# A change to a kernel

A Trainium2 kernel in raw Bass. Each change is traced through the code before it is run; then its result is given, and at the end why.

## The inputs

The reference program's inputs, by name, type and shape:

~~~text
L0_attn_x: float32 [4, 512, 256]
L0_attn_W_K: float32 [16, 128, 256]
L0_attn_W_Q: float32 [16, 128, 256]
L0_attn_W_V: float32 [16, 128, 256]
L0_attn_W_O: float32 [256, 2048]
L0_ffn_down_w: float32 [256, 128]
L0_ffn_down_b: float32 [128]
L0_ffn_up_w: float32 [128, 256]
L0_ffn_up_b: float32 [256]
L0_ffn_router_w: float32 [256, 8]
L0_ffn_router_b: float32 [8]
L0_ffn_shared_w1: float32 [128, 128]
L0_ffn_shared_b1: float32 [128]
L0_ffn_shared_w2: float32 [128, 128]
L0_ffn_shared_b2: float32 [128]
L0_ffn_core_w: float32 [256, 256]
L0_ffn_core_b: float32 [256]
L0_ffn_e0_w1: float32 [128, 128]
L0_ffn_e0_b1: float32 [128]
L0_ffn_e0_w2: float32 [128, 128]
L0_ffn_e0_b2: float32 [128]
L0_ffn_e1_w1: float32 [128, 256]
L0_ffn_e1_b1: float32 [256]
L0_ffn_e1_w2: float32 [256, 128]
L0_ffn_e1_b2: float32 [128]
L0_ffn_e2_w1: float32 [128, 384]
L0_ffn_e2_b1: float32 [384]
L0_ffn_e2_w2: float32 [384, 128]
L0_ffn_e2_b2: float32 [128]
L0_ffn_e3_w1: float32 [128, 512]
L0_ffn_e3_b1: float32 [512]
L0_ffn_e3_w2: float32 [512, 128]
L0_ffn_e3_b2: float32 [128]
L0_ffn_e4_w1: float32 [128, 128]
L0_ffn_e4_b1: float32 [128]
L0_ffn_e4_w2: float32 [128, 128]
L0_ffn_e4_b2: float32 [128]
L0_ffn_e5_w1: float32 [128, 256]
L0_ffn_e5_b1: float32 [256]
L0_ffn_e5_w2: float32 [256, 128]
L0_ffn_e5_b2: float32 [128]
L0_ffn_e6_w1: float32 [128, 384]
L0_ffn_e6_b1: float32 [384]
L0_ffn_e6_w2: float32 [384, 128]
L0_ffn_e6_b2: float32 [128]
L0_ffn_e7_w1: float32 [128, 512]
L0_ffn_e7_b1: float32 [512]
L0_ffn_e7_w2: float32 [512, 128]
L0_ffn_e7_b2: float32 [128]
L0_c: float32 [4, 256]
L0_wmod: float32 [256, 1536]
~~~

## The kernel

This version passes the check below. Parts that the changes do not touch are left out, as marked.

~~~python
from contextlib import ExitStack
import concourse.bass as bass
from concourse import mybir
F32 = mybir.dt.float32
F32R = mybir.dt.float32r
U32 = mybir.dt.uint32
ALU = mybir.AluOpType
ACT = mybir.ActivationFunctionType
AX = mybir.AxisListType
B, S, D, H, DH = 4, 512, 256, 16, 128
NU = B * H
NG = 4
HID = [128, 256, 384, 512, 128, 256, 384, 512]
NC = sum(HID) // 128
ORDER = [3, 2, 0, 1, 4, 5, 6, 7]
PLACE = [n for n, e in enumerate(ORDER) for _ in range(HID[e] // 128)]
LAG = 4
FIRST_ACC = 6
ONE_PIECE = range(13, 55)
EULER = 2.718281828459045
WARM = 60, 16, 12
INV = 1.0 / float(DH) ** 0.5
BIG = 3.0e38
F_W1, F_DOWN, F_CORE, F_SH1, F_SH2, F_UP, F_RT = 0, 2560, 2816, 3328, 3456, 3584, 3840
F_END = 3856
W2_END = NC * 128
C_ID, C_MASK, C_EXM, C_IOTA, C_COST, C_RB, C_ONE, C_END = 0, 128, 640, 800, 808, 816, 824, 832
B_DOWN, B_SH1, B_B1, B_SH2, B_END = 0, 1, 2, 22, 23
P_OFF = [0, 128, 384, 768]
S_AT = [(1, 0), (2, 256), (1, 128), (0, 0)]
S_ORDER = [(1, [0, 2]), (0, [3]), (2, [1])]
T_BLK = [(0, 4), (4, 3), (8, 2), (7, 1)]
def unit(u):
    return u // 16, (u % 16) // 4, u % 4
def attention_plan():
    pre, mid, post = {}, {}, {}
    fill = {}
    def put(where, i, *events):
        where.setdefault(i, []).extend(events)
    put(post, 0, ("ms",))
    for b in (1, 2, 3):
# ... lines 42 to 46 left out
        fill[i] = [[("st", b, 0)], [("st", b, 1)], [("st", b, 2)], [("st", b, 3)]]
        fill[i + 1] = [[("nm", b, 0)], [("nm", b, 1)]]
        put(mid, (i + 2, 0), ("h", b, 0))
        put(mid, (i + 2, 1), ("h", b, 1))
    for n in range(4, 16):
        put(pre, 16 * (n // 4 - 1) + 5 + 2 * (n % 4), ("wh", n))
    for n in range(16, 20):
        put(pre, 34 + n, ("wh", n))
    for b in range(2):
        fill[54 + 4 * b] = [[("st", B + b, k)] for k in range(4)]
        fill[55 + 4 * b] = [[("nm", B + b, 0)], [("nm", B + b, 1)]]
        put(mid, (56 + 4 * b, 0), ("h2", b, 0))
        put(mid, (56 + 4 * b, 1), ("h2", b, 1))
    put(post, 60, ("wh", 20))
    plan = [("mod0",)] + [("st", 0, k) for k in range(4)] + [
        ("silu",), ("nb", 0), ("nm", 0, 0), ("nm", 0, 1), ("mod",), ("wh", 0), ("ld", 2),
        ("h", 0, 0), ("h", 0, 1), ("wh", 1), ("ld", 3),
        ("q", 0), ("st", 1, 0), ("st", 1, 1), ("k", 0), ("wh", 2), ("ob",), ("ld", 4), ("S", 0), ("st", 1, 2), ("st", 1, 3),
        ("q", 1), ("ri", 0), ("k", 1), ("norm", 0), ("nb", 1), ("ty", 0), ("v", 0, 0), ("nm", 1, 0), ("nm", 1, 1),
        ("tr", 0), ("S", 1), ("q", 2), ("k", 2), ("ri", 1), ("norm", 1), ("ty", 1), ("v", 0, 1), ("pt", 0), ("mg",),
        ("wh", 3), ("mh",), ("tr", 1)]
    loads = {0: [5]}
    for i, events in pre.items():
        for ev in events:
            if ev[0] == "wh":
                loads.setdefault(i + 1, []).append(ev[1] + 2)
    for i in range(NU - 3):
        steps = list(fill.get(i, []))
        def add(*events):
            for ev in events:
                plan.append(ev)
                if steps and ev[0] in ("S", "q", "wo", "z", "v"):
                    plan.extend(steps.pop(0))
        add(("S", i + 2))
        add(*mid.get((i, 0), []))
        add(("q", i + 3), ("k", i + 3), ("ri", i + 2), ("norm", i + 2))
        if i >= 2:
            add(("wo", i // 2 - 1, i % 2))
        add(("ty", i + 2))
        add(*mid.get((i, 1), []))
        add(("v", i // 2 + 1, i % 2), ("pt", i + 1))
        add(*(ev for ev in pre.get(i, []) if ev[0] != "wh"))
        add(("z", i), *(ev for ev in pre.get(i, []) if ev[0] == "wh"), ("tr", i + 2))
        plan += [("ld", n) for n in loads.get(i, [])]
        plan += [ev for group in steps for ev in group]
        plan += post.get(i, [])
    u = NU - 1
    plan += [("S", u), ("wo", u // 2 - 2, 1), ("v", u // 2, 1), ("ex", u), ("ri", u), ("r", 0), ("rs", 0, 1),
             ("rs", 0, 2), ("pt", u - 1), ("ra", 0), ("wx", u // 2 - 2, 1), ("b1",)] + [("rs", 0, k) for k in range(3, 10)] + [
             ("dn", 0), ("z", u - 2)]
    return plan + [("norm", u), ("ty", u), ("tr", u), ("z", u - 1), ("ld", 22)]
def ffn_plan():
    last = NU // 2 - 1
    at = {}
    def put(t, j, *events):
        at.setdefault((t, j), []).extend(events)
    def router(b, steps, weights):
        first, exps, rest = steps
        put(*first, ("r", b))
        put(first[0], first[1] + 1, ("rs", b, 1), ("rs", b, 2))
        for c in range(4):
            put(exps[0], exps[1] + c, ("rp", b, c))
        for k, j in enumerate(rest[1], 3):
            put(rest[0], j, ("rs", b, k))
        put(*weights, ("wt", b))
    put(0, 0, ("wh", 21), ("rs", 0, 10), ("rs", 0, 11), ("rs", 0, 12))
    put(0, 1, ("wo", last - 1, 0), ("rs", 0, 13), ("rs", 0, 14))
    put(0, 2, ("wo", last - 1, 1))
    put(0, 3, ("pt", NU - 1))
    put(0, 4, ("wx", last - 1, 1), ("wh", 22))
    put(0, 6, ("wt", 0), ("wl", 0), ("wl", 1), ("wl", 2), ("st", 6, 0), ("st", 6, 1), ("d0", 0))
    put(0, 7, ("z", NU - 1), ("st", 6, 2), ("st", 6, 3), ("d0", 1))
    put(0, 8, ("nb", 6), ("d0", 2))
    put(0, 9, ("wo", last, 0), ("nm", 6, 0))
    put(0, 10, ("wo", last, 1), ("wl", 3), ("nm", 6, 1))
    put(0, 11, ("dn", 1))
    put(0, 12, ("h2", 2, 0))
    put(0, 14, ("h2", 2, 1), ("st", 7, 0))
    put(0, 15, ("st", 7, 1), ("st", 7, 2))
    put(0, 16, ("st", 7, 3), ("dta", 0))
# ... lines 127 to 147 left out
    for t in range(1, B):
        first = t == 1
        put(t, 0, ("xb", t - 1))
        if not first:
            put(t, 3, ("D", t))
        put(t, 7 if first else 6, ("o", t - 1))
# ... lines 154 to 161 left out
    chunks = B * (NC + 1)
    plan, later = [], []
    for n in range(chunks + LAG + 1):
        m = n - LAG
        if 0 <= m < chunks and EXP_OF(m) != EXP_OF(m + 1) and EXP_OF(m) != (0, 1) or m == FIRST_ACC:
            t, e = EXP_OF(m) if m != FIRST_ACC else (0, 1)
            plan.append(("acc", t, e))
            if e and 8 * t + e + 3 < 8 * B:
                later.append(8 * t + e + 3)
        while later and ("wt", later[0] // 8) in plan and ("wl", 3) in plan:
            plan.append(("wl", later.pop(0)))
        if n < chunks:
            plan.append(("w1", n))
        if LAG <= n < chunks + LAG:
            plan.append(("w2", m))
        plan += at.get(divmod(n, NC + 1), [])
    plan += [("ug", B - 1, 0), ("ug", B - 1, 1), ("o", B - 1), ("up", B - 1, 0), ("up", B - 1, 1)]
    return plan
def EXP_OF(n):
    t, j = divmod(n, NC + 1)
    return t, (0 if j == 0 else 1 + PLACE[j - 1])
MISC = {"h": True, "q": True, "k": True, "v": True, "z": True, "wo": False, "h2": True, "r": False,
        "dn": True, "up": False, "wt": False, "D": False, "mg": False, "ms": False, "dt": False}
BY_V = (0, 1, 22)
CAST_BY_POOL = (1, 21)
ACT_NM = ((0, 1), (1, 0), (1, 1), (6, 0), (6, 1), (7, 0), (7, 1))
NB_AT = {0: 1, 1: 2, 6: 3, 7: 4}
OWN = [("acc", B - 1, 8)]
def build(nc, x, ct, wmod, wat, wfa, wfb, cst, bcol, b2, ub, cb, out, scr, scw):
    attention = attention_plan()
    plan = attention + ffn_plan()
    use, rd, last_of, bank_no, used_before = {}, {}, {}, {}, {}
    for n, ev in enumerate(plan):
        if ev[0] in MISC:
            use[ev] = len(use)
            free = range(5 if n < len(attention) else 2)
# ... lines 198 to 200 left out
            if MISC[ev[0]]:
                rd[ev] = len(rd)
    accs = [ev for ev in plan if ev[0] in ("acc",)]
    acc_no = {ev[1:]: n for n, ev in enumerate(accs)}
    last_chunk = {}
    first_chunk = {}
# ... lines 207 to 209 left out
    with ExitStack() as ctx:
        def sb(name, cols, dt=F32, parts=128):
            return ctx.enter_context(nc.sbuf_tensor(name, [parts, cols], dt))
        def sem(name):
            return ctx.enter_context(nc.semaphore(name))
        hh, hl = sb("hh", 4096, F32R), sb("hl", 4096, F32R)
        W = [sb("W0", 8192, F32R), sb("W1", 8192, F32R)]
        X = sb("X", 4096)
# ... lines 218 to 221 left out
        gab = sb("gab", 1024 + 1280)
        bc = sb("bc", B_END)
        bx, rows_r = sb("bx", 128, parts=48), sb("rows", 1024, F32R, parts=96)
        oub = sb("oub", 256)
        modt = sb("modt", 32)
# ... lines 227 to 230 left out
        nb = sb("nb", 4)
# ... lines 232 to 238 left out
        Dz = sb("Dz", 128, mybir.dt.bfloat16)
        Dm = sb("Dm", 128, F32R, parts=96)
        g0z = sb("g0z", 320, F32R)
        with ExitStack() as att:
            def sa(name, cols, dt=F32):
                return att.enter_context(nc.sbuf_tensor(name, [128, cols], dt))
            qk = sa("qk", 2048, F32R)
            PB = sa("PB", 1280)
# ... lines 247 to 261 left out
        PS = [ctx.enter_context(nc.psum_tensor(f"S{n}", [128, 512], F32)) for n in range(3)]
        PT = [ctx.enter_context(nc.psum_tensor(f"T{n}", [128, 512], F32)) for n in range(2)]
        M = [ctx.enter_context(nc.psum_tensor(f"M{n}", [128, 512], F32)) for n in range(3)]
        HID_AT = PS + M[2:]
# ... lines 266 to 269 left out
        s_xh, s_nb = sem("s_xh"), sem("s_nb")
        s_ct, s_wm, s_wm2, s_c, s_b, s_bc, s_g, s_gb = (sem(n) for n in ("s_ct", "s_wm", "s_wm2", "s_c", "s_b", "s_bc", "s_g", "s_gb"))
        s_st = [sem("s_st0"), sem("s_st1")]
        s_wh, s_wl, s_wd, s_w1 = sem("s_wh"), sem("s_wl"), sem("s_wd"), sem("s_w1")
        s_sil, s_mod, s_mc, s_gr, s_gd = (sem(n) for n in ("s_sil", "s_mod", "s_mc", "s_gr", "s_gd"))
        mf, mh, me = sem("mf"), sem("mh"), sem("me")
        s_S, s_M, s_E, s_ty = (sem(n) for n in ("s_S", "s_M", "s_E", "s_ty"))
        s_pt = [sem("s_pt0"), sem("s_pt1")]
# ... lines 278 to 293 left out
        s_fin, s_out = sem("s_fin"), sem("s_out")
        def bank(ev):
            return (M + PT)[bank_no[ev]]
        def hi_done(eng, n):
            if n in CAST_BY_POOL:
                eng.wait_ge(s_w1, 1 + CAST_BY_POOL.index(n))
            else:
                eng.wait_ge(s_wh, n + (n == 0) - (n > CAST_BY_POOL[1]))
        def lo_done(eng, n):
            if n in BY_V:
                eng.wait_ge(s_wd, 1 + BY_V.index(n))
            else:
                eng.wait_ge(s_wl, n - 1)
        def hT(b, k):
            s = slice(b * 1024 + k * 512, b * 1024 + k * 512 + 512)
            return hh[:, s], hl[:, s]
        def hTc(b, k, c):
            s = slice(b * 1024 + k * 512 + c * 128, b * 1024 + k * 512 + c * 128 + 128)
            return hh[:, s], hl[:, s]
        def wt(slot, at, n):
            return W[slot][:, at:at + n], W[slot][:, 4096 + at:4096 + at + n]
        def v_at(p, c2):
            s = slice(512 * c2, 512 + 256 * c2)
            return vh[p % 2][:, s], vl[p % 2][:, s]
        def z_half(u, c2):
            e = u % 2
            return 2 * e + c2 if u // 2 % 2 == 0 else e + 2 * c2
        def zs(u):
            if u == NU - 2:
                both = ur[:, 1024:2048].rearrange("p (s a n) -> p s a n", s=2, a=2)
                return both[:, :, 0], both[:, :, 1]
            n, m = z_half(u, 0), z_half(u, 1)
            both = zt[:].rearrange("p (s a n) -> p s a n", s=4, a=2)[:, n:m + 1:m - n]
            return both[:, :, 0], both[:, :, 1]
        def zc(u, c2, c):
            if u == NU - 2:
                o = 1024 + c2 * 512 + 128 * c
                return ur[:, o:o + 128], ur[:, o + 256:o + 384]
            o = z_half(u, c2) * 512 + 128 * c
            return zt[:, o:o + 128], zt[:, o + 256:o + 384]
        def P_blocks(i, j0, n):
            a = P_OFF[i] + 128 * j0
            return PB[:, a:a + 128 * n].rearrange("p (j s c) -> p j c s", s=32, c=4)
        def Y_blocks(k, n):
            return Yt.rearrange("p (c k r) -> p k c r", c=4, k=10)[:, k:k + 3 * n - 2:3]
        def pt_part(t, c):
            return t[:].rearrange("p (b n) -> p b n", b=4)[:, :, 0:224] if c == 0 else \
                t[:].rearrange("p (b n) -> p b n", b=4)[:, :, 256:320]
        def pt_block(t, j):
            k, n = T_BLK[j]
            return t[:].rearrange("p (b k r) -> p k b r", b=4, k=10)[:, k:k + n]
        def u_at(t):
            o = (t % 2) * 1024
            return ur[:, o:o + 512], ur[:, o + 512:o + 1024]
        def gx_at(t, k):
            o = (t % 2) * 1024 + k * 512
            return gxh[:, o:o + 512], gxl[:, o:o + 512]
        def acc_at(t):
            return stage[:, 1024 + (t % 2) * 512:1536 + (t % 2) * 512]
        first_block = {"q": rt[:, 0:128], "k": rt[:, 128:256]}
        def Gs(n):
            k = (n + 2) % 5
            if k == 4:
                return G4h[:], G4l[:]
            return Gr[:, k * 1024:k * 1024 + 512], Gr[:, k * 1024 + 512:k * 1024 + 1024]
        def wb_at(i):
            o = (i % 4 > 1) * 512
            return (gab if i % 4 in (0, 3) else tmp)[:, o:o + 512]
        def wT(t):
            return rows_r[0:96, (t % 2) * 512:512 + (t % 2) * 512]
        def wF(t):
            return fb[0:8, 0:512]
        def xn_at(ev):
            return stage[:, 0:1024] if ev[:2] in (("h2", 2), ("h2", 3)) else tmp[:]
        def lane(pair, a, n):
            return pair[0][:, a:a + n], pair[1][:, a:a + n]
        def piece(n):
            if n < 16:
                return wat[n // 4][:, (n % 4) * 1024:(n % 4) * 1024 + 1024], (n // 4) % 2, (n % 4) * 1024, 1024
            if n < 20:
                a = (n - 16) * 1024
                w = min(1024, F_END - a)
                return wfa[:, a:a + w], 0, a, w
            a = (n - 20) * 1024
            w = min(1024, W2_END - a)
            return wfb[:, a:a + w], 1, a, w
        def piece_after(n):
            if n < 8:
                return None
            if n < 20:
                return ("wo", 8 * (n // 4) - 9, 1)
            return (("q", NU - 1), ("k", NU - 1), ("v", NU // 2 - 1, 1))[n - 20]
        tmp_read = [use[("h", b, 1)] + 1 for b in range(B)] + [use[("h2", b, 1)] + 1 for b in range(B)]
        def rt_done(b, k):
            return 15 * b + k + 1 if b < 2 else 32 + k if k else 29 + b
        block = ctx.enter_context(nc.Block())
        @block.sync
        def _(sp):
            def load(n):
                src, _, _, w = piece(n)
                sp.dma_start(stage[:, (n % 2) * 1024:(n % 2) * 1024 + w], src).then_inc(s_st[n % 2], 16)
            def load_x(b):
                sp.dma_start(X[:, b * 1024:b * 1024 + 1024], x[:, b * 1024:b * 1024 + 1024]).then_inc(s_x[b], 16)
# ... lines 397 to 405 left out
            for ev in plan:
# ... lines 407 to 418 left out
                elif ev[0] == "wl":
# ... lines 420 to 423 left out
                    elif i < 3:
                        sp.wait_ge(mf, use[("h2", 1, 1)] + 1)
                    else:
                        sp.wait_ge(s_ac, acc_no[divmod(i - 4, 8)[0], (i - 4) % 8 + 1] + 1)
                    row = i // 8 * 8 + ORDER[i % 8]
                    sp.dma_start(wb_at(i), scw[row:row + 1, :].broadcast_to([128, 512])).then_inc(s_wb[i % 4], 16)
                elif ev[0] == "tr":
                    u = ev[1]
                    sp.wait_ge(s_ty, u + 1)
# ... lines 433 to 437 left out
                elif ev == ("z", NU - 1):
                    sp.wait_ge(s_gd, 32)
                    sp.wait_ge(s_pt[1], 64 * (NU // 2))
                    flat = scr[1].rearrange("(o b) n -> o (b n)", o=1)
                    sp.dma_start(gab[:, 1024:2048], flat.broadcast_to([128, 1024])).then_inc(s_gb, 16)
                elif ev[0] == "up" and (ev[2] == 1 or ev[1] == B - 1):
                    _, t, c = ev
                    sp.wait_ge(s_fin, 2 * t + c + 1)
                    s = slice(t * 1024 + 512 * c * (t == B - 1), t * 1024 + 512 * (c + 1))
                    sp.dma_start(out[:, s], X[:, s]).then_inc(s_out, 16)
            sp.wait_ge(s_out, 16 * (B + 1))
        @block.gpsimd
        def _(pool):
            pool.memset(rs[:, 12:16], -0.5).then_inc(s_mh, 1)
            pool.memset(ebase[:], float(EULER)).then_inc(s_mh, 1)
            pool.dma_start(bc[:], bcol).then_inc(s_bc, 16)
            pool.memset(bx[:], 0).then_inc(s_mh, 1)
            pool.wait_ge(s_mh, 3)
            pool.dma_start(bx[0:8, :], b2).then_inc(s_b, 16)
            pool.dma_start(oub[:], ub.broadcast_to([128, 256])).then_inc(s_b, 16)
            pool.dma_start(gab[:, 0:256], cb.broadcast_to([128, 256])).then_inc(s_b, 16)
            ln_no = 0
            for ev in plan:
                if ev[0] == "st" and ev[2] == 3:
                    if ln_no == 0:
                        pool.wait_ge(s_mh, 2)
                    pool.wait_ge(s_ve, ln_no + 1)
                    pool.tensor_tensor(rs[:, 4:8], rs[:, 0:4], rs[:, 12:16], ALU.pow).then_inc(s_r0, 1)
                    ln_no += 1
                if ev[0] == "mg":
                    rg, g1, g2 = fb[0:4, 0:512], gab[0:4, 0:512], gab[0:4, 512:1024]
                    pool.wait_ge(s_ob, 2)
                    pool.wait_ge(me, use[ev] + 1)
                    pool.tensor_scalar(g2, rg, 0.0, 0.5, ALU.is_ge, ALU.subtract).then_inc(s_gr, 1)
                    pool.wait_ge(s_gr, 1)
                    pool.tensor_tensor(g1, rg, g2, ALU.mult).then_inc(s_gr, 1)
# ... lines 474 to 478 left out
                    for n in range(2):
                        pool.dma_start(scr[n], fb[0:4, 256 * n:256 * n + 256]).then_inc(s_gd, 16)
                if ev[0] == "mh":
                    pool.wait_ge(s_gd, 32)
                    flat = scr[0].rearrange("(o b) n -> o (b n)", o=1)
                    pool.dma_start(gab[:, 0:1024], flat.broadcast_to([128, 1024])).then_inc(s_g, 16)
                if ev[0] == "acc" and ev[2] > 0 and ev not in OWN:
                    _, t, e = ev
                    i = 8 * t + e - 1
                    pool.wait_ge(s_ac, acc_no[(t, e)] + 1)
                    pool.wait_ge(s_pa, i) if i else None
                    pool.tensor_tensor(acc_at(t), acc_at(t), prod[:, (i % 2) * 512:(i % 2) * 512 + 512],
                                       ALU.add).then_inc(s_pa, 1)
                if ev[0] == "rp" or ev[0] == "rs" and ev[2] == 9:
                    pool.wait_ge(s_rt, rt_done(ev[1], 2 if ev[0] == "rp" else 9))
                    if ev[0] == "rp":
                        w, dst, src = 8, rt[:, 64 + 8 * ev[2]:72 + 8 * ev[2]], rt[:, 32 + 8 * ev[2]:40 + 8 * ev[2]]
                    elif ev[1] < 2:
                        w, dst, src = 4, rt[:, 168:172], rt[:, 160:164]
                    else:
                        w, dst, src = 8, rt2[:, 272:280], rt2[:, 264:272]
                    pool.tensor_tensor(dst, ebase[:, 0:w], src, ALU.pow).then_inc(s_le, 1)
                if ev[0] == "wh" and ev[1] in CAST_BY_POOL:
                    n = ev[1]
                    _, slot, a, w = piece(n)
                    pool.wait_ge(s_st[1], 16 * (n // 2 + 1))
                    if piece_after(n):
                        pool.wait_ge(mf, use[piece_after(n)] + 1)
                    pool.tensor_copy(wt(slot, a, w)[0], stage[:, 1024:1024 + w]).then_inc(s_w1, 1)
                if ev[0] == "wh" and ev[1] not in BY_V:
                    n = ev[1]
                    _, slot, a, w = piece(n)
                    hi, lo = wt(slot, a, w)
                    hi_done(pool, n)
                    pool.tensor_tensor(lo, stage[:, (n % 2) * 1024:(n % 2) * 1024 + w], hi.bitcast(F32),
                                       ALU.subtract).then_inc(s_wl, 1)
                if ev[0] == "wx" or ev[0] == "wo" and ("wx",) + ev[1:] not in plan:
                    _, p, c2 = ev
                    a = unit(2 * p)[1] * 1024 + c2 * 512
                    pool.wait_ge(me, use[("wo", p, c2)] + 1)
                    if p:
                        pool.wait_ge(s_y, 2 * p + c2 - 1)
# ... lines 521 to 527 left out
                if ev[0] == "pt":
                    u = ev[1]
                    hi, lo = pth[u % 2], ptl[u % 2]
                    for c in range(0 if u == NU - 2 else 2):
                        pool.wait_ge(s_ph, 2 * u + c + 1)
                        pool.tensor_tensor(pt_part(lo, c), pt_part(lo, c).bitcast(F32), pt_part(hi, c).bitcast(F32),
                                           ALU.subtract).then_inc(s_pl, 1)
                if ev[0] == "hs":
                    _, t, k = ev
                    pool.wait_ge(me, use[("h2", t, 1)] + 1)
                    pool.wait_ge(mf, use[("h2", 3, 1)] + 1)
                    a, l = hT(t, k)
                    pool.wait_ge(s_xg, 2 * t + k)
                    pool.tensor_tensor(stage[:, 0:512], a.bitcast(F32), l.bitcast(F32), ALU.add).then_inc(s_hs, 1)
                if ev[0] == "xb":
                    t = ev[1]
                    g = gab[:, 1024 + t * 256:1280 + t * 256]
                    if t:
                        pool.wait_ge(s_xb, 2 * t)
                    pool.wait_ge(s_xn, 2 * (B + t) + 2)
                    pool.wait_ge(s_gb, 16)
                    pool.tensor_tensor(gob[:], oub[:], g, ALU.mult).then_inc(s_xb, 1)
                    pool.wait_ge(s_xb, 2 * t + 1)
                    y = X[:, t * 1024:t * 1024 + 1024].rearrange("p (a n) -> p a n", a=4)
                    gg = gob[:].rearrange("p (a n) -> p a n", a=1)
                    pool.tensor_tensor(y, y, gg.broadcast_to([128, 4, 256]), ALU.add).then_inc(s_xb, 1)
                if ev[0] == "up" and ev[1] < B - 1:
                    _, t, c = ev
# ... lines 556 to 560 left out
        def _(act):
            act.dma_start(sil[:, 0:8], ct).then_inc(s_ct, 16)
            def exps(u, ns):
                for n in ns:
                    bk, chunks = S_ORDER[n]
                    act.wait_ge(s_M, 3 * u + n + 1)
                    if u > 0 and n == 0:
                        act.wait_ge(s_ty, u)
                    for i in chunks:
                        w = 128 * (i + 1)
                        a = S_AT[i][1]
                        ins = act.activation(PB[:, P_OFF[i]:P_OFF[i] + w], PS[bk][:, a:a + w], ACT.Exp,
                                             bias=nb[:, i:i + 1], scale=-1.0, accum_out=sm[:, i:i + 1])
                    ins.then_inc(s_E, 1)
            for ev in plan:
# ... lines 576 to 579 left out
                elif kind == "b1":
                    act.wait_ge(s_bc, 16)
                    act.activation(g0[:, 0:20], bc[:, B_B1:B_B1 + 20], ACT.Gelu).then_inc(s_g0, 1)
                elif kind == "wh" and ev[1] not in CAST_BY_POOL:
                    n = ev[1]
                    _, slot, a, w = piece(n)
# ... lines 586 to 588 left out
                    act.copy(wt(slot, a, w)[0], stage[:, (n % 2) * 1024:(n % 2) * 1024 + w]).then_inc(s_wh, 1)
                elif kind == "nm" and ev[1:] in ACT_NM:
                    _, n, k = ev
                    b = n % B
                    dst = stage if n >= 6 else tmp
                    act.wait_ge(s_nb, NB_AT[n])
                    if n == 6:
                        act.wait_ge(s_wd, 1 + BY_V.index(22))
                    elif n and k == 0:
                        act.wait_ge(mf, tmp_read[n - 1])
                    for c in (2 * k, 2 * k + 1):
                        s = slice(b * 1024 + 256 * c, b * 1024 + 256 * c + 256)
                        ins = act.activation(dst[:, 256 * c:256 * c + 256], X[:, s], ACT.Identity,
                                             bias=rs[:, 8 + c:9 + c], scale=rs[:, 4 + c:5 + c])
                    ins.then_inc(s_xn, 1)
                elif kind in ("h", "h2"):
                    _, b, k = ev
                    o = 0 if kind == "h" else 16
                    act.wait_ge(mf, use[ev] + 1)
                    if use[ev] == 0:
                        act.wait_ge(s_mc, 1)
                    bias = modt[:, o + 4 * k + b:o + 4 * k + b + 1]
                    scale = modt[:, o + 8 + 4 * k + b:o + 9 + 4 * k + b]
                    act.activation(hT(b, k)[0], bank(ev)[:], ACT.Identity, bias=bias, scale=scale).then_inc(mh, 1)
                    act.activation(bank(ev)[:], bank(ev)[:], ACT.Identity, bias=bias, scale=scale).then_inc(s_v, 1)
                elif kind == "norm":
                    u = ev[1]
                    act.wait_ge(s_ri, u + 1)
                    for i in (1, 0, 2, 3):
                        p = PB[:, P_OFF[i]:P_OFF[i] + 128 * (i + 1)]
                        act.activation(p, p, ACT.Copy, scale=ri[:, i:i + 1]).then_inc(s_P3, 1)
                elif kind in ("q", "k", "v", "z"):
                    act.wait_ge(mf, use[ev] + 1)
# ... lines 622 to 627 left out
                    else:
                        dst = zs(ev[1])[0]
                    src = bank(ev)[:].rearrange("p (s n) -> p s n", s=2) if kind == "z" else bank(ev)[:]
                    if kind == "v" and ev[2] == 1:
                        act.copy(v3[ev[1] % 2][:], bank(ev)[:, 256:512])
                        src = bank(ev)[:, 0:256]
                    act.copy(dst, src).then_inc(mh, 1)
                    if kind == "q" and ev[1] >= 2:
                        exps(ev[1] - 1, [0, 1])
                    if kind == "k" and ev[1] >= 2:
                        exps(ev[1] - 1, [2])
                elif kind == "ex" or ev == ("S", 0):
                    exps(ev[1], [0, 1, 2])
                elif kind == "ra":
# ... lines 642 to 650 left out
                elif kind == "dn":
                    t = ev[1]
                    act.wait_ge(mf, use[ev] + 1)
                    if t:
                        act.wait_ge(me, use[("dn", t - 1)] + 1)
                    act.activation(u_at(t)[0], bank(ev)[:], ACT.Gelu,
                                   bias=bc[:, B_DOWN:B_DOWN + 1]).then_inc(mh, 1)
                    act.activation(bank(ev)[:], bank(ev)[:], ACT.Gelu,
                                   bias=bc[:, B_DOWN:B_DOWN + 1]).then_inc(s_v, 1)
                elif kind == "gx":
# ... lines 661 to 673 left out
                    act.wait_ge(s_f1, n + 1)
                    act.activation(Gs(n)[0], HID_AT[n % 4][:], ACT.Gelu, bias=bias).then_inc(s_gh, 1)
                    act.activation(HID_AT[n % 4][:], HID_AT[n % 4][:], ACT.Gelu, bias=bias).then_inc(s_v, 1)
        @block.tensor
        def _(pe):
            def mm3(o, lhs, rhs, start, stop, **kw):
                pe.matmul(o, lhs[0], rhs[0], start=start, stop=False, **kw)
                pe.matmul(o, lhs[0], rhs[1], start=False, stop=False, **kw)
                return pe.matmul(o, lhs[1], rhs[0], start=False, stop=stop, **kw)
            pe.wait_ge(s_z, 1)
            def warm(n):
                for _ in range(n):
                    pe.matmul(PT[0][:, 0:128], Dz[:], Dz[:], start=True, stop=True)
            warm(WARM[0])
            ln_no = 0
            for ev in plan:
                kind = ev[0]
                if kind in MISC:
                    m = use[ev]
                    o = bank(ev)
                    if used_before[ev] and kind != "dt":
                        pe.wait_ge(me, use[used_before[ev]] + 1)
                if kind == "mod":
                    pe.wait_ge(s_wm, 16)
                    pe.wait_ge(s_sil, 2)
                    wm = PB[:, 0:1024].rearrange("p (k n) -> p k n", k=2)
                    sl = sil[:, 16:24].rearrange("p (k n) -> p k n", k=2)
                    for n in range(4):
                        for k in range(2):
                            ins = pe.matmul(PS[0][:, 4 * n:4 * n + 4], wm[:, k, 128 * n:128 * n + 128], sl[:, k, :],
                                            start=(k == 0), stop=(k == 1))
                    ins.then_inc(s_mod, 1)
                    warm(WARM[1])
                elif kind == "mg":
                    pe.wait_ge(s_wm2, 16)
                    wm = X[:, 2048:4096].rearrange("p (k n) -> p k n", k=2)
                    for k in range(2):
                        ins = pe.matmul(o[0:4, :], sl[:, k, :], wm[:, k, 0:512], start=(k == 0), stop=(k == 1))
                    ins.then_inc(mf, 1)
                elif kind == "ms":
                    for n in range(4):
                        for k in range(2):
                            ins = pe.matmul(o[:, 4 * n:4 * n + 4], wm[:, k, 512 + 128 * n:640 + 128 * n],
                                            sl[:, k, :], start=(k == 0), stop=(k == 1))
                    ins.then_inc(mf, 1)
                elif kind in ("h", "h2"):
                    _, b, k = ev
                    if k == 0:
                        pe.wait_ge(s_xn, 2 * ln_no + 2)
                        ln_no += 1
                    if m == 0:
                        pe.wait_ge(s_id, 16)
                    for c in range(4):
                        ins = pe.transpose(o[:, 128 * c:128 * c + 128],
                                           xn_at(ev)[:, 256 * c + 128 * k:256 * c + 128 * k + 128], ident)
                    ins.then_inc(mf, 1)
                    if ev == ("h", 0, 1):
                        warm(WARM[2])
                elif kind in ("q", "k"):
                    g, b, h = unit(ev[1])
                    if h == 0:
                        pe.wait_ge(me, use[("h", b, 0)] + 1)
                        pc = 4 * g + (kind == "k")
                        lo_done(pe, pc)
                    a = (kind == "k") * 1024 + h * 128
                    for k in range(2):
                        if k and h == 0:
                            pe.wait_ge(me, use[("h", b, 1)] + 1)
                        ins = mm3(o[:], wt(g % 2, a + 512 * k, 128), hT(b, k), k == 0, k == 1)
                    ins.then_inc(mf, 1)
                elif kind == "v":
                    _, p, c2 = ev
                    g, b, h = unit(2 * p)
                    lo_done(pe, 4 * g + 2)
                    for c in range(2):
                        for k in range(2):
                            ins = mm3(o[:, 256 * c:256 * c + 256], hTc(b, k, 2 * c2 + c),
                                      wt(g % 2, 2048 + 512 * k + 128 * h, 256), k == 0, k == 1)
                    ins.then_inc(mf, 1)
                elif kind == "S":
                    u = ev[1]
                    pe.wait_ge(me, use[("k", u)] + 1)
                    if u == 0:
                        pe.wait_ge(s_mc, 1)
                    if u in ONE_PIECE:
                        pe.wait_ge(s_q0, 2 * ONE_PIECE.index(u) + 2)
                    q = (qk[:, 0:512], qk[:, 512:1024])
                    kk = (qk[:, 1024:1536], qk[:, 1536:2048])
                    for n, (bk, chunks) in enumerate(S_ORDER):
                        if u > 0:
                            pe.wait_ge(s_E, 3 * u - 3 + n + 1)
                        for i in chunks:
                            a, w = S_AT[i][1], 128 * (i + 1)
                            if i == 0 and u in ONE_PIECE:
                                pe.matmul(PS[bk][:, a:a + w], first_block["q"], first_block["k"], start=True, stop=True)
                            else:
                                ins = mm3(PS[bk][:, a:a + w], lane(q, 128 * i, 128), lane(kk, 0, w), True, True)
                        ins.then_inc(s_S, 1)
                elif kind == "z":
# ... lines 773 to 800 left out
                elif kind == "r":
                    b = ev[1]
                    lo_done(pe, 19)
                    pe.wait_ge(me, use[("h2", b, 1)] + 1)
                    both = W[0][:].rearrange("p (a n) -> p a n", a=2)
                    for c in range(4):
# ... lines 807 to 812 left out
                elif kind == "dn":
                    t = ev[1]
                    lo_done(pe, 19)
                    pe.wait_ge(me, use[("h2", t, 1)] + 1)
                    for k in range(2):
                        ins = mm3(o[:], wt(0, F_DOWN + 128 * k, 128), hT(t, k), k == 0, k == 1)
                    ins.then_inc(mf, 1)
                elif kind == "w1":
# ... lines 821 to 830 left out
                    a = F_SH1 if j == 0 else F_W1 + 128 * (j - 1)
                    mm3(HID_AT[n % 4][:], wt(0, a, 128), u_at(t), True, True).then_inc(s_f1, 1)
                elif kind == "w2":
                    n = ev[1]
                    t, j = divmod(n, NC + 1)
                    X_ = acc_no[EXP_OF(n)]
# ... lines 837 to 858 left out
                elif kind == "dt":
                    pe.wait_ge(s_dc, 1)
                    pe.matmul(o[0:8, 256:384], cc[0:48, C_ONE:C_ONE + 8], bx[:], start=True, stop=True).then_inc(mf, 1)
                elif kind == "wt":
                    t = ev[1]
# ... lines 864 to 868 left out
                elif kind == "D":
                    t = ev[1]
                    pe.wait_ge(me, use[("wt", t)] + 1)
                    pe.wait_ge(me, use[("dt",)] + 1)
                    pe.matmul(o[:], Dm[:], wT(t), start=True, stop=True).then_inc(mf, 1)
                elif kind == "ug":
                    _, t, c2 = ev
# ... lines 876 to 895 left out
        def _(v):
            chain = [0]
            s_l = ctx.enter_context(nc.semaphore("s_l"))
            def link(ins):
                chain[0] += 1
                ins.then_inc(s_l, 1)
                v.wait_ge(s_l, chain[0])
            def bcast(ap, shape):
                return ap.broadcast_to(shape)
            def weights(b):
                w4 = wg[:, 32 * b:32 * b + 32].rearrange("p (c a n) -> p c a n", c=4, a=1)
                o4 = wgw[:, 0:384].rearrange("p (c a n) -> p c a n", c=4, a=3)
                if b:
                    v.wait_ge(mf, use[("wt", b - 1)] + 1)
                link(v.tensor_copy(o4[:, :, 0:2, 0:8], w4.broadcast_to([128, 4, 2, 8])))
                return v.tensor_tensor(o4[:, :, 2:3, 0:8], w4, o4[:, :, 0:1, 0:8].bitcast(F32), ALU.subtract)
            def router(ev, b, k):
# ... lines 913 to 925 left out
                def per(ap):
                    return bcast(ap.rearrange("p (a n) -> p a n", n=1), [128, n, 8])
# ... lines 928 to 960 left out
                if k == 10:
                    v.wait_ge(s_le, (1, 6, 7)[b])
                    return v.tensor_scalar(ga_, ee, 1.0, None, ALU.add)
                if k == 11:
                    return v.reciprocal(ga_, ga_)
# ... lines 966 to 974 left out
                return weights(b)
            def silu():
                v.wait_ge(s_ct, 16)
                v.wait_ge(s_sil, 1)
                link(v.tensor_scalar(sil[:, 16:24], sil[:, 8:16], 1.0, None, ALU.add))
                link(v.reciprocal(sil[:, 16:24], sil[:, 16:24]))
                v.tensor_tensor(sil[:, 16:24], sil[:, 16:24], sil[:, 0:8], ALU.mult).then_inc(s_sil, 1)
            xv = 0
            for ev in plan:
                kind = ev[0]
                if kind == "mod0":
                    v.memset(Dz[:], 0).then_inc(s_z, 1)
                elif kind == "mod":
                    v.wait_ge(s_mod, 1)
                    v.tensor_copy(modt[:, 0:8], PS[0][:, 0:8])
                    v.tensor_scalar(modt[:, 8:16], PS[0][:, 8:16], 1.0, None, ALU.add).then_inc(s_mc, 1)
                elif kind == "ob":
                    v.wait_ge(s_b, 48)
                    v.wait_ge(s_bc, 16)
                    v.tensor_tensor(oub[:], oub[:], gab[:, 0:256], ALU.add).then_inc(s_ob, 1)
                    v.tensor_scalar(bc[:, B_SH2:B_SH2 + 1], bc[:, B_SH2:B_SH2 + 1], 0.1, None, ALU.mult).then_inc(s_ob, 1)
                elif kind == "mg":
                    v.wait_ge(mf, use[ev] + 1)
                    v.tensor_copy(fb[0:4, 0:512], bank(ev)[0:4, :]).then_inc(me, 1)
                elif kind == "ms":
                    v.wait_ge(mf, use[ev] + 1)
                    v.tensor_copy(modt[:, 16:24], bank(ev)[:, 0:8])
                    v.tensor_scalar(modt[:, 24:32], bank(ev)[:, 8:16], 1.0, None, ALU.add).then_inc(me, 1)
                elif kind == "wh" and ev[1] in BY_V:
                    n = ev[1]
                    _, slot, a, w = piece(n)
                    hi, lo = wt(slot, a, w)
                    hi_done(v, n)
                    v.tensor_tensor(lo, stage[:, (n % 2) * 1024:(n % 2) * 1024 + w], hi.bitcast(F32), ALU.subtract)\
                     .then_inc(s_wd, 1)
                elif kind == "silu":
                    silu()
                elif kind == "st":
                    _, n, k = ev
# ... lines 1014 to 1032 left out
                    else:
                        v.wait_ge(s_st_, 3 * n + 3)
                        v.tensor_scalar(rs[:, 0:4], mv[:, 1:8:2], 1e-5, None, ALU.add).then_inc(s_ve, 1)
                elif kind == "nb":
                    n = ev[1]
# ... lines 1038 to 1052 left out
                elif kind in ("h", "h2"):
                    _, b, k = ev
                    hi, lo = hT(b, k)
                    xv += 1
                    v.wait_ge(mh, rd[ev] + 1)
                    v.wait_ge(s_v, xv)
                    v.tensor_tensor(lo, bank(ev)[:], hi.bitcast(F32), ALU.subtract).then_inc(me, 1)
                elif kind in ("q", "k", "v", "z"):
                    v.wait_ge(mh, rd[ev] + 1)
                    if kind == "q":
                        hi, lo = qk[:, 0:512], qk[:, 512:1024]
# ... lines 1064 to 1070 left out
                    if kind == "v" and ev[2] == 1:
                        src = bank(ev)[:, 0:256]
                    v.tensor_tensor(lo, src, hi.bitcast(F32), ALU.subtract).then_inc(me, 1)
                elif kind == "S":
                    u = ev[1]
# ... lines 1076 to 1173 left out
                elif kind == "D":
                    t = ev[1]
                    if t == 0:
                        v.wait_ge(s_pa, 8)
                        v.wait_ge(mf, use[ev] + 1)
                        v.tensor_tensor(acc_at(t), acc_at(t), bank(ev)[:], ALU.add).then_inc(me, 1)
                    else:
                        v.wait_ge(mf, use[ev] + 1)
                        if t >= 2:
                            v.wait_ge(s_oc, t - 1)
                        v.tensor_scalar(acc_at(t), bank(ev)[:], bc[:, B_SH2:B_SH2 + 1], None, ALU.add).then_inc(me, 1)
                elif kind == "acc" and ev not in OWN:
                    _, t, e = ev
# ... lines 1187 to 1227 left out
                elif kind == "dn":
                    v.wait_ge(mh, rd[ev] + 1)
                    xv += 1
                    v.wait_ge(s_v, xv)
                    hi, lo = u_at(ev[1])
                    v.tensor_tensor(lo, bank(ev)[:], hi.bitcast(F32), ALU.subtract).then_inc(me, 1)
                elif kind == "gx":
                    _, t, k = ev
# ... lines 1236 to 1238 left out
                    hi, lo = gx_at(t, k)
                    v.tensor_tensor(lo, stage[:, 512:1024], hi.bitcast(F32), ALU.subtract).then_inc(s_xl, 1)
                elif kind == "w1":
                    n = ev[1]
# ... lines 1243 to 1245 left out
                    hi, lo = Gs(n)
                    v.tensor_tensor(lo, HID_AT[n % 4][:], hi.bitcast(F32), ALU.subtract).then_inc(s_gl, 1)
                elif kind == "up":
                    _, t, c2 = ev
# ... lines 1250 to 1266 left out
def kernel(**inputs):
# ... lines 1268 to 1270 left out
    A = {k: np.asarray(v) for k, v in inputs.items()}
    f = "L0_ffn_"
    def rowsplit(w):
        k = w.shape[0] // 128
        return w.reshape(k, 128, -1).transpose(1, 0, 2).reshape(128, -1)
    def perhead(w):
        return w.reshape(4, 4, 128, 2, 128).transpose(0, 4, 3, 1, 2).reshape(4, 128, 1024)
# ... lines 1278 to 1295 left out
    cst[32:48, C_ONE:C_ONE + 8] = np.tile(np.eye(8), (2, 1))
    cst[:, C_RB:C_RB + 8] = A[f + "router_b"][None]
    wm = A["L0_wmod"]
    wm = np.concatenate([wm[:, 0:768], wm[:, 1280:1536], wm[:, 768:1280]], 1)
    ins = {
        "x": rowsplit(A["L0_attn_x"].reshape(2048, 256)),
        "ct": rowsplit(np.ascontiguousarray(A["L0_c"].T)),
        "wmod": np.concatenate([rowsplit(wm[:, 0:512]), rowsplit(wm[:, 512:])], 1),
        "wat": wat, "wfa": wfa, "wfb": wfb, "cst": cst, "bcol": bcol, "b2": b2,
        "ub": A[f + "up_b"][None], "cb": A[f + "core_b"][None],
# ... lines 1306 to 1308 left out
    for name, a in ins.items():
        arrays["in_" + name] = np.ascontiguousarray(a)
        aps[name] = nc.dram_tensor("in_" + name, a.shape, F32, kind="ExternalInput").ap()
    out = nc.dram_tensor("out_0", (128, 4096), F32, kind="ExternalOutput").ap()
    scr = nc.dram_tensor("scr", (2, 4, 256), F32, kind="Internal").ap()
    scw = nc.dram_tensor("scw", (8 * B, 512), F32, kind="Internal").ap()
# ... lines 1315 to 1319 left out
~~~

## The check

Each version is built for the chip and then run in the instruction-level simulator with its race detector on. The run must end, and the outputs must be finite and agree with the reference within bounds. A version can fail by a data race, a semaphore race, a deadlock, NaN or inf, wrong values, a read of memory that it has not written, or a refusal by the build. The simulator fills memory that was never written with NaN and refuses most reads of bytes that still belong to an earlier tile.

## Change 1, to the kernel above

~~~diff
--- before.py
+++ after.py
@@ -18,7 +18,7 @@
 FIRST_ACC = 6
 ONE_PIECE = range(13, 55)
 EULER = 2.718281828459045
-WARM = 60, 16, 12
+WARM = 86, 22, 8
 INV = 1.0 / float(DH) ** 0.5
 BIG = 3.0e38
 F_W1, F_DOWN, F_CORE, F_SH1, F_SH2, F_UP, F_RT = 0, 2560, 2816, 3328, 3456, 3584, 3840
@@ -59,13 +59,13 @@
         put(mid, (56 + 4 * b, 1), ("h2", b, 1))
     put(post, 60, ("wh", 20))
     plan = [("mod0",)] + [("st", 0, k) for k in range(4)] + [
-        ("silu",), ("nb", 0), ("nm", 0, 0), ("nm", 0, 1), ("mod",), ("wh", 0), ("ld", 2),
-        ("h", 0, 0), ("h", 0, 1), ("wh", 1), ("ld", 3),
+        ("bs",), ("silu",), ("nb", 0), ("nm", 0, 0), ("nm", 0, 1), ("hx", 0), ("mod", 0), ("hx", 1), ("mod", 1), ("wh", 0),
+        ("ld", 2), ("h", 0, 0), ("h", 0, 1), ("wh", 1), ("ld", 3),
         ("q", 0), ("st", 1, 0), ("st", 1, 1), ("k", 0), ("wh", 2), ("ob",), ("ld", 4), ("S", 0), ("st", 1, 2), ("st", 1, 3),
         ("q", 1), ("ri", 0), ("k", 1), ("norm", 0), ("nb", 1), ("ty", 0), ("v", 0, 0), ("nm", 1, 0), ("nm", 1, 1),
         ("tr", 0), ("S", 1), ("q", 2), ("k", 2), ("ri", 1), ("norm", 1), ("ty", 1), ("v", 0, 1), ("pt", 0), ("mg",),
-        ("wh", 3), ("mh",), ("tr", 1)]
-    loads = {0: [5]}
+        ("wh", 3), ("tr", 1)]
+    loads = {1: [5]}
     for i, events in pre.items():
         for ev in events:
             if ev[0] == "wh":
@@ -85,6 +85,7 @@
         add(("ty", i + 2))
         add(*mid.get((i, 1), []))
         add(("v", i // 2 + 1, i % 2), ("pt", i + 1))
+        plan += [("lo", 3), ("mh",)] if i == 0 else []
         add(*(ev for ev in pre.get(i, []) if ev[0] != "wh"))
         add(("z", i), *(ev for ev in pre.get(i, []) if ev[0] == "wh"), ("tr", i + 2))
         plan += [("ld", n) for n in loads.get(i, [])]
@@ -182,7 +183,7 @@
     return t, (0 if j == 0 else 1 + PLACE[j - 1])
 MISC = {"h": True, "q": True, "k": True, "v": True, "z": True, "wo": False, "h2": True, "r": False,
         "dn": True, "up": False, "wt": False, "D": False, "mg": False, "ms": False, "dt": False}
-BY_V = (0, 1, 22)
+BY_V = (0, 22)
 CAST_BY_POOL = (1, 21)
 ACT_NM = ((0, 1), (1, 0), (1, 1), (6, 0), (6, 1), (7, 0), (7, 1))
 NB_AT = {0: 1, 1: 2, 6: 3, 7: 4}
@@ -303,7 +304,7 @@
             if n in BY_V:
                 eng.wait_ge(s_wd, 1 + BY_V.index(n))
             else:
-                eng.wait_ge(s_wl, n - 1)
+                eng.wait_ge(s_wl, n)
         def hT(b, k):
             s = slice(b * 1024 + k * 512, b * 1024 + k * 512 + 512)
             return hh[:, s], hl[:, s]
@@ -454,10 +455,11 @@
             pool.memset(bx[:], 0).then_inc(s_mh, 1)
             pool.wait_ge(s_mh, 3)
             pool.dma_start(bx[0:8, :], b2).then_inc(s_b, 16)
-            pool.dma_start(oub[:], ub.broadcast_to([128, 256])).then_inc(s_b, 16)
-            pool.dma_start(gab[:, 0:256], cb.broadcast_to([128, 256])).then_inc(s_b, 16)
             ln_no = 0
             for ev in plan:
+                if ev[0] == "bs":
+                    pool.dma_start(oub[:], ub.broadcast_to([128, 256])).then_inc(s_b, 16)
+                    pool.dma_start(gab[:, 0:256], cb.broadcast_to([128, 256])).then_inc(s_b, 16)
                 if ev[0] == "st" and ev[2] == 3:
                     if ln_no == 0:
                         pool.wait_ge(s_mh, 2)
@@ -505,7 +507,7 @@
                     if piece_after(n):
                         pool.wait_ge(mf, use[piece_after(n)] + 1)
                     pool.tensor_copy(wt(slot, a, w)[0], stage[:, 1024:1024 + w]).then_inc(s_w1, 1)
-                if ev[0] == "wh" and ev[1] not in BY_V:
+                if ev[0] == "wh" and ev[1] != 3 and ev[1] not in BY_V or ev[0] == "lo":
                     n = ev[1]
                     _, slot, a, w = piece(n)
                     hi, lo = wt(slot, a, w)
@@ -605,8 +607,8 @@
                     _, b, k = ev
                     o = 0 if kind == "h" else 16
                     act.wait_ge(mf, use[ev] + 1)
-                    if use[ev] == 0:
-                        act.wait_ge(s_mc, 1)
+                    if ev[:2] == ("h", 0):
+                        act.wait_ge(s_mc, k + 1)
                     bias = modt[:, o + 4 * k + b:o + 4 * k + b + 1]
                     scale = modt[:, o + 8 + 4 * k + b:o + 9 + 4 * k + b]
                     act.activation(hT(b, k)[0], bank(ev)[:], ACT.Identity, bias=bias, scale=scale).then_inc(mh, 1)
@@ -683,7 +685,7 @@
             pe.wait_ge(s_z, 1)
             def warm(n):
                 for _ in range(n):
-                    pe.matmul(PT[0][:, 0:128], Dz[:], Dz[:], start=True, stop=True)
+                    pe.matmul(PS[2][:, 0:128], Dz[:], Dz[:], start=True, stop=True)
             warm(WARM[0])
             ln_no = 0
             for ev in plan:
@@ -698,12 +700,13 @@
                     pe.wait_ge(s_sil, 2)
                     wm = PB[:, 0:1024].rearrange("p (k n) -> p k n", k=2)
                     sl = sil[:, 16:24].rearrange("p (k n) -> p k n", k=2)
-                    for n in range(4):
+                    for m, n in enumerate((ev[1], 2 + ev[1])):
                         for k in range(2):
-                            ins = pe.matmul(PS[0][:, 4 * n:4 * n + 4], wm[:, k, 128 * n:128 * n + 128], sl[:, k, :],
+                            ins = pe.matmul(PS[ev[1]][:, 4 * m:4 * m + 4], wm[:, k, 128 * n:128 * n + 128], sl[:, k, :],
                                             start=(k == 0), stop=(k == 1))
                     ins.then_inc(s_mod, 1)
-                    warm(WARM[1])
+                    if ev[1]:
+                        warm(WARM[1])
                 elif kind == "mg":
                     pe.wait_ge(s_wm2, 16)
                     wm = X[:, 2048:4096].rearrange("p (k n) -> p k n", k=2)
@@ -716,19 +719,20 @@
                             ins = pe.matmul(o[:, 4 * n:4 * n + 4], wm[:, k, 512 + 128 * n:640 + 128 * n],
                                             sl[:, k, :], start=(k == 0), stop=(k == 1))
                     ins.then_inc(mf, 1)
-                elif kind in ("h", "h2"):
+                elif kind == "hx" or kind in ("h", "h2") and ev[:2] != ("h", 0):
+                    if kind == "hx":
+                        ev = ("h", 0, ev[1])
+                        o = bank(ev)
                     _, b, k = ev
                     if k == 0:
                         pe.wait_ge(s_xn, 2 * ln_no + 2)
                         ln_no += 1
-                    if m == 0:
+                    if use[ev] == 0:
                         pe.wait_ge(s_id, 16)
                     for c in range(4):
                         ins = pe.transpose(o[:, 128 * c:128 * c + 128],
                                            xn_at(ev)[:, 256 * c + 128 * k:256 * c + 128 * k + 128], ident)
                     ins.then_inc(mf, 1)
-                    if ev == ("h", 0, 1):
-                        warm(WARM[2])
                 elif kind in ("q", "k"):
                     g, b, h = unit(ev[1])
                     if h == 0:
@@ -741,6 +745,8 @@
                             pe.wait_ge(me, use[("h", b, 1)] + 1)
                         ins = mm3(o[:], wt(g % 2, a + 512 * k, 128), hT(b, k), k == 0, k == 1)
                     ins.then_inc(mf, 1)
+                    if ev == ("k", 0):
+                        warm(WARM[2])
                 elif kind == "v":
                     _, p, c2 = ev
                     g, b, h = unit(2 * p)
@@ -754,7 +760,7 @@
                     u = ev[1]
                     pe.wait_ge(me, use[("k", u)] + 1)
                     if u == 0:
-                        pe.wait_ge(s_mc, 1)
+                        pe.wait_ge(s_mc, 2)
                     if u in ONE_PIECE:
                         pe.wait_ge(s_q0, 2 * ONE_PIECE.index(u) + 2)
                     q = (qk[:, 0:512], qk[:, 512:1024])
@@ -985,9 +991,10 @@
                 if kind == "mod0":
                     v.memset(Dz[:], 0).then_inc(s_z, 1)
                 elif kind == "mod":
-                    v.wait_ge(s_mod, 1)
-                    v.tensor_copy(modt[:, 0:8], PS[0][:, 0:8])
-                    v.tensor_scalar(modt[:, 8:16], PS[0][:, 8:16], 1.0, None, ALU.add).then_inc(s_mc, 1)
+                    k = ev[1]
+                    v.wait_ge(s_mod, k + 1)
+                    v.tensor_copy(modt[:, 4 * k:4 * k + 4], PS[k][:, 0:4])
+                    v.tensor_scalar(modt[:, 8 + 4 * k:12 + 4 * k], PS[k][:, 4:8], 1.0, None, ALU.add).then_inc(s_mc, 1)
                 elif kind == "ob":
                     v.wait_ge(s_b, 48)
                     v.wait_ge(s_bc, 16)
~~~

### Trace

1. The diff in order.
- `WARM` becomes 86, 22, 8.
- The plan gains `("bs",)`, `("hx", 0)` and `("hx", 1)`. `("mod",)` splits into `("mod", 0)` and `("mod", 1)`.
- `("mh",)` moves into trip i=0 behind a new `("lo", 3)`, and `ld 5` moves from trip 0 to trip 1.
- `BY_V` loses 1, and `lo_done` waits `s_wl >= n`.
- The Pool DMAs into `oub` and `gab[:, 0:256]` move to "bs" (`s_b`).
- Pool skips the low part of piece 3 at "wh" and does it at "lo".
- ACT "h" waits `s_mc >= k + 1` when b=0.
- `warm` writes `PS[2]`, not `PT[0]`.
- "mod" writes `PS[0]` and `PS[1]`, and `s_mod` and `s_mc` reach 2.
- The transposes of `("h", 0, k)` are issued at "hx". `warm(WARM[2])` follows `("k", 0)`, and S(0) waits `s_mc >= 2`.

2. Do the new names index correctly? `plan += [("lo", 3), ("mh",)] if i == 0 else []` parses as plus-assign of the conditional list. On PE, "hx" is not in `MISC`, so the branch itself sets `ev = ("h", 0, ev[1])` and `o = bank(ev)`. `use` and `bank_no` are filled before the engines run, so both exist. `("h", 0, k)` still takes use 0 and 1. The order of `MISC` events is unchanged, since hx, bs, lo, mod and mh are not in `MISC`. On PE, `("h", 0, k)` matches no printed branch and issues nothing there, so there is no double transpose.

3. Does `mf` keep its count? hx 0 gives 1, hx 1 gives 2, and q(0) gives 3. ACT waits `use + 1` = 1 and 2. ACT's nm(1,0) waits `tmp_read[0]` = 2, so `tmp` is rewritten only after both transposes. The `used_before` wait is skipped at "hx", but uses 0 and 1 are the first in the plan and no earlier `MISC` event owns a bank. The old warm matmuls in `PT[0]` are gone from that pool too.

4. Can hx before mod block? PE at hx 0 waits `s_xn >= 2`, supplied by V's nm(0,0) and ACT's nm(0,1). Both stand earlier in the plan and depend on statistics, ACT's also on `s_nb`, not on `s_mc`. V then waits `s_mod >= 1`, which PE gives after hx 0. PE's `s_sil >= 2` comes from V's `silu()`, also earlier. Each printed wait here points backwards in the plan, so no cycle forms.

5. Column mapping of mod. For k=0, n runs over (0, 2) with m = 0, 1: `PS[0][:, 0:4]` is block 0 and `[4:8]` is block 2. V copies them to `modt[:, 0:4]` and to `modt[:, 8:12]` with 1 added. For k=1, blocks 1 and 3 go to `4:8` and `12:16`. The old layout had blocks 0 and 1 in 0:8 and blocks 2 and 3 in 8:16, so the contents are equal. ACT's h(0,k) reads columns `4k` and `8+4k`, both covered by `s_mc >= k + 1`. Later b values follow h(0,1) in ACT's order, hence `s_mc` = 2. The rebinding of `m` is harmless, because the old `if m == 0` became `use[ev] == 0`.

6. Bank conflicts. V reads `PS[0]` while PE writes hx 1's bank, `PS[1]`, then `PS[2]`. V reads `PS[1]` after `s_mod` 2, while PE runs 22 warm matmuls in `PS[2]`. The PSUM page of the Trainium skill says that two engines in one bank and quadrant collide; these are different banks. S(0) is PE's next writer of `PS[1]` and `PS[0]`, and it waits `s_mc >= 2`, which V increments on its last read. `PS[2]` has no reader before S(0): ACT's `exps(0, ...)` waits on `s_M`, downstream of S(0). The 8 warm matmuls after k(0) precede S(0) on PE, and matmuls complete in program order by the TensorE page. S(0) reopens the bank with start=True, so no stale bits carry over. `PB` as mod weights is overwritten only by exps(0), after that same chain.

7. Does `s_wl` still name the right piece? Pool's low parts now run 1, 2, 3 (at lo), 4, and so on to 21. `wh 4` sits at `pre[5]`, since 16·0+5 = 5, after lo 3 in trip 0, so the order holds. The count after piece n is n: 1→1, 3→3, 19→19, 21→21. Piece 0 uses `s_wd` 1, and piece 22 uses `s_wd` = 1 + index = 2, which ACT's nm(6) also computes through `BY_V.index(22)`.

8. Piece 1 on Pool: `tensor_copy` increments `s_w1`, then `hi_done(pool, 1)` waits for 1 before the subtract. This closes the read across Q7 cores. V skips wh 1 through `BY_V`. PE's k(0) waits `s_wl >= 1`, and nothing before wh 1 on Pool needs k(0).

9. Piece 3: is `stage[:, 1024:2048]` held until lo 3? ACT's cast gives `s_wh` 3 (pieces 0, 2, 3), and Pool's `hi_done` waits for 3. The next load into the odd slot is `ld 5`, now in trip 1, after lo 3 in plan order. The load's own wait is left out. If it goes through `lo_done` for piece 3 it becomes `s_wl >= 3`, which is exact. An old literal there could be stale, but that is not shown. Piece 3's matrix is first needed by "wo" at trip 2. Pool reaches lo 3 after pt(1), whose `s_ph` comes from earlier events, so it cannot wait on lo 3.

10. The delayed mh: `s_gd >= 32` comes from mg's DMAs, which are earlier on Pool. Its `gab[:, 0:1024]` destination follows mg's use of `gab` as scratch. Gate users belong to "wx"/"wo", from trip 2 on. All engines walk one plan, so a reader in the output steps still stands after mh.

11. The bs DMAs: `s_b` still totals 48 before V's "ob", and "bs" stands well before "ob" in the plan. Pool only has to pass st(0,3), which needs `s_ve` 1 from V's first statistics. The mg scratch write into `gab` waits `s_ob` 2, after V has read it.

12. Weighing: no printed line gives a fault. The riskiest new access is V's read of `PS[k]` with PE running on; separate banks and `pe.wait_ge(s_mc, 2)` close it. Next is the renumbered `s_wl`, closed by the Pool order 1, 2, lo 3, wh 4. What remains open is hidden waits with literal counts in the sync and ACT parts. The forecast is a pass.

Verdict before the run: it passes the check (chance of passing: 87 in 100).

### Result

The version passed the check. It also gave the right result on a Trainium2 chip.

## Why change 1 passed

A near version failed with a data race:

~~~text
PsumBankConflict: PSUM bank conflict (core 0): Activation READ(T0) and the earlier PE WRITE(T0) both use PSUM bank 3, partitions 0-31, and nothing orders them: the earlier instruction is PE instruction #144 and engine Activation is only synchronized with PE instructions through #136.
Prior Instruction I-3654 :  PE Matmult out=[dt.float32@T0_set:[[512, 128], [1, 128]]] in=[dt.bfloat16@Dz_set:[[128, 128], [1, 128]], dt.bfloat16@Dz_set:[[128, 128], [1, 128]]] start_tensor_calc=True stop_tensor_calc=True tile_size=(128, 128) tile_position=(0, 0) 
[cut]
~~~

From that version to this one:

~~~diff
--- before.py
+++ after.py
@@ -686,5 +686,5 @@
             def warm(n):
                 for _ in range(n):
-                    pe.matmul(PT[0][:, 0:128], Dz[:], Dz[:], start=True, stop=True)
+                    pe.matmul(PS[2][:, 0:128], Dz[:], Dz[:], start=True, stop=True)
             warm(WARM[0])
             ln_no = 0
~~~

The weakest place is the third warm-up burst, which this change moves behind `("k", 0)` on PE. With `warm` writing `PS[2][:, 0:128]`, it touches columns 0 to 127 of a bank that has no printed reader until S(0) has written its own columns, 256 to 511, there; ACT's `exps` wait on `s_M`, downstream of S(0).

The near version differs only in `PT[0]`. Its message names an Activation read of T0, ordered with PE only through #136, against PE write #144. One instruction each for transposes and matmuls gives 86 + 4 + 4 + 4 + 4 + 22 + 6 + 6 = 136, the last matmul of k(0), and 8 more give 144, the last of that burst. So the read is likely ACT's use of k(0)'s bank after `act.wait_ge(mf, use[ev] + 1)`, an increment that precedes the burst. The allocation lines are left out, but k(0) is use 3, which fits `(M + PT)[3]`. Columns 0 to 127 of k(0)'s result would also be overwritten by zeros.

In the kernel before the change, the burst stood after `("h", 0, 1)`, ahead of q(0) and k(0), so PE order put k(0)'s matmuls after it.

The deciding rule, that two engines must not touch one bank and quadrant unordered, comes from the message and the PSUM page.

The trace in hindsight. Step 6 decided it: it placed the 8 matmuls after k(0) in `PS[2]`, found no reader there before S(0), and closed the write against S(0) by PE order. It did not say that the old bank would have collided with ACT's read of k(0), and step 12 ranked V's read of `PS[k]` as riskier.

Step 8 is loose where it speaks of a read across Q7 cores: both Pool instructions start at partition 0 and cover all 128 partitions, so each core reads only what it wrote itself, and the printed wait orders the two in any case.

Step 9 rested on the hidden wait of `ld 5`, and step 10 guessed the gate readers and took plan order for order between engines. The pass settles both doubts for the checker, and the correct result on the chip shows no harm in that run.

To carry over. When dummy warm-up matmuls move to a later point in PE's stream, check which result their PSUM bank holds there and whether another engine still reads it. The completion increment of that result does not cover matmuls issued after it.
